# A change to a kernel

A Trainium2 kernel in Tile for eight cores. Each change is traced through the code before it is run; then its result is given, and at the end why.

## The inputs

From the reference program:

~~~python
kernel_name = 'mk_adj_preln_d2_adj_r2_f6cdd2'
_drawn_inputs = setup_float32
def setup_float32(seed: int=0):
    np.random.seed(seed)
    _w = jnp.asarray
    def _rec_inputs():
        import jax
        import jax.numpy as jnp
        _gk = jax.random.key(0)
        x = -0.000929 + 1 * jax.random.normal(jax.random.fold_in(_gk, 1), (8192, 128), jnp.float32)
        _a = jax.random.bernoulli(jax.random.fold_in(_gk, 2), 0.000976562, (8192, 8192))
        _a = jnp.logical_or(_a, jnp.eye(8192, dtype=bool))
        _af = _a.astype(jnp.float32)
        adj = _af
        return (x, adj)
    x, adj = _rec_inputs()
    def _L0_gnn_setup():
        import jax, jax.numpy as jnp
        import numpy as np
        N = 4096
        D = 128
        EPS = 1e-07
        NEG = -1000000000.0
        key = jax.random.key(0)
        kx, ka, kb = jax.random.split(key, 3)
        x = jax.random.normal(kx, (N, D), dtype=jnp.float32)
        adj = jax.random.randint(ka, (N, N), 0, 2).astype(jnp.float32)
        adj = adj.at[jnp.arange(N), jnp.arange(N)].set(1.0)
        beta = jax.random.uniform(kb, (1,), dtype=jnp.float32)
        return {'x': x, 'adj': adj, 'beta': beta}
    _L0_gnn_all = _L0_gnn_setup()
    _L0_gnn_in = {k: v for k, v in _L0_gnn_all.items() if k in ('beta',)}
    del _L0_gnn_all
    def _L1_gnn_setup():
        import jax, jax.numpy as jnp
        import numpy as np
        K = 2
        NEG = -9000000000000000.0
        N, C, CO = (3072, 128, 128)
        def _ln(x, g, b, eps=1e-05):
            m = x.mean(-1, keepdims=True)
            v = ((x - m) ** 2).mean(-1, keepdims=True)
            return (x - m) / jnp.sqrt(v + eps) * g + b
        key = jax.random.key(0)
        ks = jax.random.split(key, 6)
        x = jax.random.normal(ks[0], (N, C), jnp.float32)
        adj = (jax.random.uniform(ks[1], (N, N)) < 0.01).astype(jnp.float32)
        ff0_w = jax.random.normal(ks[2], (K, C, C), jnp.float32) / np.float32(np.sqrt(C))
        ff1_w = jax.random.normal(ks[3], (K, CO, C), jnp.float32) / np.float32(np.sqrt(C))
        attn_w = jax.random.normal(ks[4], (K, 2 * C), jnp.float32) / np.float32(np.sqrt(2 * C))
        return dict(x=x, adj=adj, ff0_w=ff0_w, ff1_w=ff1_w, attn_w=attn_w, g1=jnp.ones((C,), jnp.float32), b1=jnp.zeros((C,), jnp.float32), g2=jnp.ones((C,), jnp.float32), b2=jnp.zeros((C,), jnp.float32))
    _L1_gnn_all = _L1_gnn_setup()
    _L1_gnn_in = {k: v for k, v in _L1_gnn_all.items() if k in ('ff0_w', 'ff1_w', 'attn_w', 'g1', 'b1', 'g2', 'b2')}
    del _L1_gnn_all
    return {'x': x, 'adj': adj, 'L0_gnn_beta': _L0_gnn_in['beta'], 'L1_gnn_ff0_w': _L1_gnn_in['ff0_w'], 'L1_gnn_ff1_w': _L1_gnn_in['ff1_w'], 'L1_gnn_attn_w': _L1_gnn_in['attn_w'], 'L1_gnn_g1': _L1_gnn_in['g1'], 'L1_gnn_b1': _L1_gnn_in['b1'], 'L1_gnn_g2': _L1_gnn_in['g2'], 'L1_gnn_b2': _L1_gnn_in['b2']}
def setup_float32(seed=0):
    import zlib
    import numpy as np
    out = dict(_drawn_inputs(seed))
    spreads = {'L1_gnn_g1': (1.0, 0.2),
     'L1_gnn_b1': (0.0, 0.1),
     'L1_gnn_g2': (1.0, 0.2),
     'L1_gnn_b2': (0.0, 0.1)}
    factors = {}
    for name, (base, spread) in spreads.items():
        noise = np.random.default_rng([zlib.crc32(name.encode()), seed]).standard_normal(out[name].shape)
        drawn = base * np.exp(spread * noise) if base else spread * noise
        out[name] = jnp.asarray(drawn.astype(out[name].dtype))
    for name, factor in factors.items():
        out[name] = (out[name] * factor).astype(out[name].dtype)
    return out
def setup_inputs():
    return {k: jnp.asarray(v).astype(jnp.bfloat16) for k, v in setup_float32(0).items()}
~~~

## The kernel

This version passes the check below. Parts that the changes do not touch are left out, as marked.

~~~python
import numpy as np
import ml_dtypes
import concourse.bass as bass
import concourse.tile as tile
from concourse import mybir
from concourse.kernels.custom_comms.mesh import tile_mesh_allgather_device
BF = mybir.dt.bfloat16
F32 = mybir.dt.float32
I32 = mybir.dt.int32
A = mybir.AluOpType
AF = mybir.ActivationFunctionType
AX = mybir.AxisListType
PSUM = bass.MemoryType.PSUM
GROUPS = [list(range(8))]
N, D, T = 8192, 128, 8
W1C = 130
W2C = 132
def input_shard_spec():
    s = (("core_a", "core_b", "hbm"), None)
    return {"x": s, "adj": s}
def rsqrt(nc, pool, out, in_, add, tag):
    nc.vector.tensor_scalar(out=out, in0=in_, scalar1=add, scalar2=None, op0=A.add)
    nc.scalar.activation(out=out, in_=out, func=AF.Ln)
    nc.scalar.activation(out=out, in_=out, func=AF.Exp, scale=-0.5)
def ln_stats(nc, pool, src, tag):
    st = pool.tile([128, 6], F32, name=tag + "st")
    mv = pool.tile([128, 2], F32, name=tag + "mv")
    rs = pool.tile([128, 1], F32, name=tag + "rs")
    nc.vector.bn_stats(out=st[:], in_=src)
    nc.vector.bn_aggr(out=mv[:], in_=st[:])
    rsqrt(nc, pool, rs[:], mv[:, 1:2], 1e-5, tag)
    return mv[:, 0:1], rs[:]
class K:
    pass
def load_consts(tc, nc, pool, tp, psum, ins, k):
    w0 = tp.tile([128, 2, 128], BF, name="w0")
    w1 = tp.tile([128, 2, 128], BF, name="w1")
    nc.gpsimd.dma_start(out=w0[:], in_=ins["L1_gnn_ff0_w"][:, :, :].rearrange("k o c -> o k c"))
    nc.gpsimd.dma_start(out=w1[:], in_=ins["L1_gnn_ff1_w"][:, :, :].rearrange("k o c -> o k c"))
    raw = tp.tile([8, 128], BF, name="raw")
    nc.gpsimd.dma_start(out=raw[0:4, :], in_=ins["L1_gnn_attn_w"][:, :].rearrange("k (s c) -> (k s) c", s=2))
    for i, nm in enumerate(("g1", "b1", "g2", "b2")):
        nc.gpsimd.dma_start(out=raw[4 + i:5 + i, :], in_=ins["L1_gnn_" + nm][:].unsqueeze(0))
    pc = psum.tile([128, 512], F32, name="po")
    nc.tensor.matmul(out=pc[:, 0:8], lhsT=raw[:, :], rhs=k.ident[0:8, 0:8], start=True, stop=True)
    col = tp.tile([128, 8], BF, name="col")
    colf = tp.tile([128, 8], F32, name="colf")
    nc.vector.tensor_copy(out=col[:], in_=pc[:, 0:8])
    nc.vector.tensor_copy(out=colf[:], in_=pc[:, 0:8])
    ones = tp.tile([128, 128], BF, name="ones")
    nc.vector.memset(ones[:], 1.0)
    k.onerow = pool.tile([1, 128], BF, name="onerow")
    nc.vector.memset(k.onerow[:], 1.0)
    bb1 = tp.tile([128, 2, 128], BF, name="bb1")
    nc.vector.tensor_scalar(out=bb1[:, 0, :], in0=ones[:], scalar1=colf[:, 5:6], scalar2=None, op0=A.mult)
    nc.vector.tensor_scalar(out=bb1[:, 1, :], in0=ones[:], scalar1=colf[:, 7:8], scalar2=None, op0=A.mult)
    k.w0g = pool.tile([128, 2, 129], BF, name="w0g")
    k.w1g = pool.tile([128, 2, 128], BF, name="w1g")
    k.c0 = pool.tile([128, 2, 128], F32, name="c0")
    k.c1 = pool.tile([128, 2, 128], F32, name="c1")
    for src, dst, cst, g, which in ((w0, k.w0g, k.c0, 4, 0), (w1, k.w1g, k.c1, 6, 1)):
        pw = psum.tile([128, 512], F32, name="po")
        for h in range(2):
            nc.tensor.matmul(out=pw[:, 128 * h:128 * h + 128], lhsT=src[:, h, :], rhs=k.ident, start=True, stop=True)
        pw2 = pw[:, 0:256].rearrange("p (h c) -> p h c", h=2)
        wt = tp.tile([128, 2, 128], BF, name="wt%d" % which)
        nc.vector.tensor_copy(out=wt[:], in_=pw2)
        nc.vector.tensor_scalar(out=dst[:, :, 0:128], in0=pw2, scalar1=colf[:, g:g + 1], scalar2=None, op0=A.mult)
        pb = psum.tile([128, 512], F32, name="po")
        nc.tensor.matmul(out=pb[:, 0:256], lhsT=bb1[:, which, :], rhs=wt[:].rearrange("p h c -> p (h c)"), start=True, stop=True)
        nc.vector.tensor_copy(out=cst[:], in_=pb[:, 0:256].rearrange("p (h c) -> p h c", h=2))
    pv = psum.tile([128, 512], F32, name="po")
    for h in range(2):
        nc.tensor.matmul(out=pv[:, 2 * h:2 * h + 2], lhsT=w0[:, h, :], rhs=col[:, 2 * h:2 * h + 2], start=True, stop=True)
    vraw = tp.tile([128, 5], BF, name="vraw")
    k.v = pool.tile([128, 5], BF, name="v")
    vf = tp.tile([128, 5], F32, name="vf")
# ... lines 78 to 81 left out
    inv = tp.tile([128, 128], BF, name="inv")
    nc.vector.memset(inv[:], 1.0 / 128)
    pq = psum.tile([128, 512], F32, name="po")
    nc.tensor.matmul(out=pq[:, 0:256], lhsT=k.ident[:, 127:128].to_broadcast([128, 128]), rhs=k.w0g[:, :, 0:128], start=True, stop=True)
    nc.tensor.matmul(out=pq[:, 256:261], lhsT=inv[:], rhs=k.v[:], start=True, stop=True)
    nc.vector.tensor_tensor(out=k.w0g[:, :, 0:128], in0=k.w0g[:, :, 0:128], in1=pq[:, 0:256].rearrange("p (h c) -> p h c", h=2), op=A.subtract)
    nc.vector.tensor_tensor(out=k.v[:], in0=k.v[:], in1=pq[:, 256:261], op=A.subtract)
    for h in range(2):
        nc.vector.tensor_copy(out=k.w0g[:, h, 128:129], in_=k.ident[:, 127:128])
    ps = psum.tile([128, 512], F32, name="po")
    nc.tensor.matmul(out=ps[:, 0:5], lhsT=bb1[:, 0, :], rhs=vraw[:], start=True, stop=True)
    k.vb = pool.tile([128, 5], F32, name="vb")
    nc.vector.tensor_copy(out=k.vb[:], in_=ps[:, 0:5])
    k.c1row = pool.tile([1, 2, 128], BF, name="c1row")
    nc.vector.tensor_copy(out=k.c1row[:], in_=k.c1[0:1, :, :])
def stage_a(tc, nc, pool, tp, ins, k):
    k.mine = pool.tile([128, T * W1S], BF, name="mine1")
    m3 = k.mine[:].rearrange("p (t w) -> p t w", t=T)
    st = tp.tile([128, T, 6], F32, name="ast")
    mv = tp.tile([128, T, 2], F32, name="amv")
    rs = tp.tile([128, T], F32, name="ars")
    uu = tp.tile([128, T], F32, name="auu")
    ri = tp.tile([128, T], F32, name="ari")
    u = k.hown[:, :, 0:128]
    k.n = pool.tile([128, T], F32, name="nrm")
    for t in range(T):
        nc.vector.bn_stats(out=st[:, t, :], in_=k.x[:, t, :])
    for t in range(T):
        nc.vector.bn_aggr(out=mv[:, t, :], in_=st[:, t, :])
    for t in range(T):
        nc.vector.tensor_scalar(out=u[:, t, :], in0=k.x[:, t, :], scalar1=mv[:, t, 0:1], scalar2=0.0, op0=A.subtract, op1=A.max)
    for t in range(T):
        nc.scalar.activation(out=m3[:, t, 0:128], in_=u[:, t, :], func=AF.Square, accum_out=uu[:, t:t + 1])
    nc.vector.tensor_scalar(out=rs[:], in0=mv[:, :, 1], scalar1=1e-5, scalar2=None, op0=A.add)
    nc.vector.tensor_scalar(out=uu[:], in0=uu[:], scalar1=1e-30, scalar2=None, op0=A.max)
    nc.scalar.activation(out=rs[:], in_=rs[:], func=AF.Ln)
    nc.scalar.activation(out=uu[:], in_=uu[:], func=AF.Ln)
    nc.scalar.activation(out=ri[:], in_=uu[:], func=AF.Exp, scale=-0.5)
    nc.vector.tensor_tensor(out=rs[:], in0=uu[:], in1=rs[:], op=A.subtract)
    nc.scalar.activation(out=k.n[:], in_=rs[:], func=AF.Exp, scale=0.5)
    nc.vector.tensor_copy(out=m3[:, :, 128], in_=k.n[:])
    nc.vector.tensor_tensor(out=m3[:, :, 129], in0=k.n[:], in1=m3[:, :, 128], op=A.subtract)
    for t in range(T):
        nc.vector.tensor_scalar(out=m3[:, t, 0:128], in0=u[:, t, :], scalar1=ri[:, t:t + 1], scalar2=None, op0=A.mult)
def dense(tc, nc, ins, k, every1, own_out):
    adj = ins["adj"]
    pid = nc.partition_id()
    with tc.tile_pool(name="dp", bufs=1) as dp, tc.tile_pool(name="dq", bufs=1, space=PSUM) as dq:
        Am = dp.tile([128, N], BF, name="dA")
        h2o = dp.tile([128, T * 128], BF, name="dh2")
        x1o = dp.tile([128, T * 128], F32, name="dx1")
        sto = dp.tile([128, T * 4], F32, name="dst")
        mine2 = dp.tile([128, T * W2C], BF, name="dm2")
        e3 = every1[:].rearrange("p c (t w) -> p (c t) w", w=W1C)
        S = dp.tile([128, N], F32, name="dS")
        E = dp.tile([128, N], BF, name="dE")
        ET = dp.tile([128, 512], BF, name="dET")
        hT = dp.tile([128, N], BF, name="dhT")
        hi = dp.tile([128, 128], BF, name="dhi")
        hiT = dp.tile([128, 128], BF, name="dhiT")
        mx = dp.tile([128, 16], F32, name="dmx")
        nmx = dp.tile([128, 1], F32, name="dnmx")
        dn = dp.tile([128, 16], F32, name="ddn")
        den = dp.tile([128, 1], F32, name="dden")
        ni = dp.tile([128, 1], F32, name="dni")
        w = dp.tile([128, 512], F32, name="dw")
        am = dp.tile([128, 512], F32, name="dam")
        tmp = dp.tile([128, 128], F32, name="dtmp")
        x1 = dp.tile([128, 128], F32, name="dx")
        hb = dp.tile([128, 128], BF, name="dhb")
        xh = dp.tile([128, 128], BF, name="dxh")
        row = dp.tile([128, W2C], BF, name="drow")
        sf = dp.tile([128, 4], F32, name="dsf")
        pS = [dq.tile([128, 512], F32, name="dpS%d" % i) for i in range(2)]
        pN = dq.tile([128, 512], F32, name="dpN")
        pT = dq.tile([128, 512], F32, name="dpT")
        pV = dq.tile([128, 512], F32, name="dpV")
        pE = dq.tile([128, 512], F32, name="dpE")
# ... lines 160 to 176 left out
        with tc.tile_pool(name="dv", bufs=1) as dv:
            V = dv.tile([128, 64, 128], BF, name="dV")
# ... lines 179 to 183 left out
            nall = dv.tile([128, 64], F32, name="dnall")
# ... lines 185 to 226 left out
        with tc.tile_pool(name="dw", bufs=1) as dw:
            every2 = dw.tile([128, 8, T * W2C], BF, name="dev2")
            tile_mesh_allgather_device(tc, every2[:], mine2[:], "R p f -> S p R f", replica_groups=GROUPS)
            f3 = every2[:].rearrange("p c (t w) -> p (c t) w", w=W2C)
            with tc.For_i(0, T, 1) as t:
# ... lines 232 to 237 left out
                for h in range(2):
# ... lines 239 to 251 left out
                    nc.vector.tensor_scalar(out=hb[:], in0=pV[:, 0:128], scalar1=den[:], scalar2=None, op0=A.mult)
                    nc.tensor.matmul(out=pE[:, 0:128], lhsT=hb[:], rhs=k.ident, start=True, stop=True)
                    nc.vector.tensor_copy(out=xh[:], in_=pE[:, 0:128])
                    nc.tensor.matmul(out=pE[:, 0:128], lhsT=xh[:], rhs=k.w0g[:, h, 0:128], start=True, stop=True)
# ... lines 256 to 258 left out
                    nc.vector.tensor_scalar(out=hb[:], in0=tmp[:], scalar1=m, scalar2=r, op0=A.subtract, op1=A.mult)
                    nc.tensor.matmul(out=pE[:, 0:128], lhsT=hb[:], rhs=k.ident, start=True, stop=True)
                    nc.vector.tensor_copy(out=xh[:], in_=pE[:, 0:128])
                    nc.tensor.matmul(out=pE[:, 0:128], lhsT=xh[:], rhs=k.w1g[:, h, :], start=True, stop=True)
# ... lines 263 to 269 left out
AQ = 6
W1S = W1C
W2S = 132
WIN = 40
SR = 104
NG = 17
U16 = mybir.dt.int16
def sparse_consts(tc, nc, pool, tp, t1, ins, k):
    k.beta = pool.tile([128, 1], F32, name="beta")
    bb = tp.tile([128, 1], BF, name="betab")
    nc.sync.dma_start(out=bb[:], in_=ins["L0_gnn_beta"][:].unsqueeze(0).to_broadcast([128, 1]))
    nc.vector.tensor_copy(out=k.beta[:], in_=bb[:])
    bf = ml_dtypes.bfloat16
    i = np.arange(128)
    packed = np.zeros((128, 17), np.float32)
    packed[i, i % 16] = 2.0 ** (i // 16)
    packed[:, 16] = 1.0
    tri = (i[:, None] <= i[None, :]).astype(np.float32)
    dsc = np.diag(2.0 ** (i // 16))
    iota = np.concatenate([40 - np.arange(40), 1 + np.arange(40)])
    cat = np.concatenate([packed, tri, dsc, np.eye(128), np.broadcast_to(iota, (128, 80))], axis=1).astype(bf)
    tab = nc.inline_tensor(cat)
    k.cat = pool.tile([128, cat.shape[1]], BF, name="cat")
    nc.sync.dma_start(out=k.cat[:], in_=tab[:, :])
    k.packed = k.cat[:, 0:17]
    k.tri = k.cat[:, 17:145]
    k.dsc = k.cat[:, 145:273]
    k.ident = k.cat[:, 273:401]
    k.iota = k.cat[:, 401:481]
    bm = np.concatenate([np.broadcast_to((1 << (i // 16)).reshape(1, 128), (128, 128)), np.diag(1 << (i // 16))], axis=1).astype(np.int16)
    bt = nc.inline_tensor(bm)
    k.imask = t1.tile([128, 256], U16, name="imask")
    nc.gpsimd.dma_start(out=k.imask[:], in_=bt[:, :])
    k.bitm = k.imask[:, 0:128].rearrange("p (a b) -> p a b", a=8)
    k.eyem = k.imask[:, 128:256]
    no = np.ones((8, 8, 2, 32), np.float32)
    for c in range(8):
        for t in range(8):
            b = 8 * c + t
            no[c, t, b % 2, b // 2] = 0.0
    nt = nc.inline_tensor(no.reshape(8, 512).astype(bf))
    k.notown = t1.tile([128, T, 64], BF, name="notown")
    nc.gpsimd.dma_start(out=k.notown[:].rearrange("p t b -> p (t b)"), in_=nt[bass.ds(k.pid, 1), :].to_broadcast([128, 512]))
    k.eps = pool.tile([128, 1], F32, name="epsc")
    nc.gpsimd.memset(k.eps[:], 1e-5)
    k.nab = pool.tile([128, 1], F32, name="nab")
    nc.vector.tensor_scalar(out=k.nab[:], in0=k.beta[:], scalar1=-1.0, scalar2=None, op0=A.mult)
    nc.vector.tensor_tensor(out=k.nab[:], in0=k.nab[:], in1=k.beta[:], op=A.min)
def selcols(t, k, m, z):
    o = (32 * t + m) * SR + 64 * z
    return k.sel[:, o:o + 64]
def gather(nc, t, k, out, g, rhs):
    for z in range(2):
        for hf in range(2):
            m = 2 * g + hf
            nc.tensor.matmul(out=out[64 * hf:64 * hf + 64, :], lhsT=selcols(t, k, m, z), rhs=rhs(2 * m + z), start=z == 0, stop=z == 1, tile_position=(0, 64 * hf), skip_group_check=True)
def own_pairs(tc, nc, tp, psum, k):
    for c in range(2):
        pa = psum.tile([128, 512], F32, name="po")
        for q in range(4):
            nc.tensor.matmul(out=pa[:, 128 * q:128 * q + 128], lhsT=k.hiT[:, 4 * c + q, :], rhs=k.hiTb[:, 4 * c + q, :], start=True, stop=True)
        nc.scalar.activation(out=k.Eown[:, 4 * c:4 * c + 4, :], in_=pa[:].rearrange("p (t i) -> p t i", t=4), func=AF.Exp)
        pd = psum.tile([128, 512], F32, name="po")
        for q in range(4):
            nc.tensor.matmul(out=pd[:, 128 * q:128 * q + 128], lhsT=k.adg[:, 4 * c + q, :], rhs=k.dsc, start=True, stop=True)
        mo = k.M[:, 4 * c:4 * c + 4, 16, :]
        nc.vector.tensor_copy(out=mo, in_=pd[:].rearrange("p (t i) -> p t i", t=4))
        nc.vector.tensor_tensor(out=k.Eown[:, 4 * c:4 * c + 4, :], in0=k.Eown[:, 4 * c:4 * c + 4, :], in1=mo, op=A.mult)
        nc.vector.tensor_tensor(out=mo, in0=mo, in1=k.eyem.unsqueeze(1).to_broadcast([128, 4, 128]), op=A.max)
def front(tc, nc, t, k, fp, aq, pw, pf, adj):
    wsb = k.wp.tile([128, 64, 17], BF, name="wsb")
    for qd in range(4):
        a = []
        for e in range(2):
            a.append(aq.tile([128, 1024], BF, name="aq"))
            o = 2048 * qd + 1024 * e
            nc.sync.dma_start(out=a[e][:], in_=adj[t * 128:t * 128 + 128, o:o + 1024])
        p = pw.tile([128, 512], F32, name="pw")
        for b in range(16):
            nc.tensor.matmul(out=p[:, 17 * b:17 * b + 17], lhsT=a[b // 8][:, 128 * (b % 8):128 * (b % 8) + 128], rhs=k.packed, start=True, stop=True)
        nc.scalar.activation(out=wsb[:, 16 * qd:16 * qd + 16, :], in_=p[:, 0:272].rearrange("p (b w) -> p b w", w=17), func=AF.Copy)
        yield
    af = k.act[:, t, :]
    nc.vector.scalar_tensor_tensor(out=af.rearrange("p (z m) -> p z m", z=2), in0=wsb[:, :, 16].rearrange("p (m z) -> p z m", z=2), scalar=0.0,
                                   in1=k.notown[:, t, :].rearrange("p (z m) -> p z m", z=2), op0=A.is_gt, op1=A.mult)
    pp = pw.tile([128, 512], F32, name="pw")
    nc.tensor.matmul(out=pp[:, 0:64], lhsT=k.tri, rhs=af, start=True, stop=True)
    posm = fp.tile([128, 64], BF, name="posm")
    nc.vector.tensor_tensor(out=posm[:], in0=pp[:, 0:64], in1=af, op=A.mult)
    px = k.pxp.tile([128, 64, 40], BF, name="px")
    nc.gpsimd.tensor_copy(out=px[:].rearrange("p (m z) s -> p z m s", z=2), in_=posm[:].rearrange("p (z m) -> p z m", z=2).unsqueeze(3).to_broadcast([128, 2, 32, 40]))
    sel = k.sel[:, t * 32 * SR:(t + 1) * 32 * SR].rearrange("p (m r) -> p m r", r=SR)[:, :, 24:104]
    nc.vector.tensor_tensor(out=sel, in0=px[:].rearrange("p (m z) s -> p m (z s)", z=2), in1=k.iota.unsqueeze(1).to_broadcast([128, 32, 80]), op=A.is_equal)
    yield
    pg = pf.tile([128, 512], F32, name="pf")
    for g in range(16):
        gather(nc, t, k, pg[:, 16 * g:16 * g + 16], g, lambda b: wsb[:, b, 0:16])
    gw = fp.tile([128, 16, 16], U16, name="gw")
    nc.vector.tensor_copy(out=gw[:], in_=pg[:, 0:256].rearrange("p (g w) -> p g w", w=16))
    nc.vector.tensor_tensor(out=k.M[:, t, 0:16, :].rearrange("p g (k w) -> p g k w", w=16), in0=gw[:].unsqueeze(2).to_broadcast([128, 16, 8, 16]),
                            in1=k.bitm.unsqueeze(1).to_broadcast([128, 16, 8, 16]), op=A.bitwise_and)
    yield
PIECES = ((0, 3), (3, 3), (6, 3), (9, 3), (12, 2), (14, 2))
def scale_values(nc, V, Vn, ns, c):
    gs = slice(8 * c, 8 * c + 8)
    nc.gpsimd.tensor_tensor(out=ns[:, gs], in0=V[:, gs, 128], in1=V[:, gs, 129], op=A.add)
    nc.gpsimd.tensor_tensor(out=Vn[:, gs, 0:128], in0=V[:, gs, 0:128], in1=ns[:, gs].unsqueeze(2).to_broadcast([128, 8, 128]), op=A.mult)
def layer0(tc, nc, t, k, bp, pb, pm, e3):
    V = bp.tile([128, 16, W1S], BF, name="V")
    Vn = k.Vn[t % 2]
    GT = k.gtp.tile([128, 2048], BF, name="GT")
    E = bp.tile([128, 16, 128], BF, name="E")
    ns = bp.tile([128, 16], F32, name="ns")
    for g0, ng in PIECES:
        pv = pb.tile([128, 512], F32, name="pb")
        for g in range(g0, g0 + ng):
            o = W1S * (g - g0)
            gather(nc, t, k, pv[:, o:o + W1S], g, lambda b: e3[:, b, :])
        nc.scalar.activation(out=V[:, g0:g0 + ng, :], in_=pv[:, 0:W1S * ng].rearrange("p (g d) -> p g d", d=W1S), func=AF.Copy)
        if g0 == 12:
            scale_values(nc, V, Vn, ns, 0)
        elif g0 == 14:
            scale_values(nc, V, Vn, ns, 1)
        yield
    for pc in range(4):
        pg = pb.tile([128, 512], F32, name="pb")
        for q in range(4):
            nc.tensor.matmul(out=pg[:, 128 * q:128 * q + 128], lhsT=V[:, 4 * pc + q, 0:128], rhs=k.ident, start=True, stop=True)
        if pc == 3:
            nc.vector.tensor_copy(out=GT[:, 512 * pc:512 * pc + 512], in_=pg[:])
        else:
            nc.scalar.activation(out=GT[:, 512 * pc:512 * pc + 512], in_=pg[:], func=AF.Copy)
        yield
    for pc in range(4):
        pS = pb.tile([128, 512], F32, name="pb")
        for q in range(4):
            g = 4 * pc + q
            nc.tensor.matmul(out=pS[:, 128 * q:128 * q + 128], lhsT=GT[:, 128 * g:128 * g + 128], rhs=k.hiTb[:, t, :], start=True, stop=True)
        nc.scalar.activation(out=E[:, 4 * pc:4 * pc + 4, :], in_=pS[:].rearrange("p (g i) -> p g i", i=128), func=AF.Exp)
        if pc % 2:
            gs = slice(4 * pc - 4, 4 * pc + 4)
            nc.vector.tensor_tensor(out=E[:, gs, :], in0=E[:, gs, :], in1=k.M[:, t, gs, :], op=A.mult)
        yield
    po = pm.tile([128, 512], F32, name="po")
    nc.tensor.matmul(out=po[:, 0:129], lhsT=k.Eown[:, t, :], rhs=k.hown[:, t, :], start=True, stop=False)
    for g in range(16):
        nc.tensor.matmul(out=po[:, 0:129], lhsT=E[:, g, :], rhs=Vn[:, g, :], start=False, stop=g == 15)
    rd = bp.tile([128, 1], F32, name="rd")
    nc.vector.tensor_copy(out=k.den0[:, t:t + 1], in_=po[:, 128:129])
    nc.vector.reciprocal(out=rd[:], in_=po[:, 128:129])
    x1 = k.x1[:, t, :]
    nc.vector.scalar_tensor_tensor(out=x1, in0=po[:, 0:128], scalar=rd[:], in1=k.x[:, t, :], op0=A.mult, op1=A.add)
    st = bp.tile([128, 6], F32, name="st")
    mv = bp.tile([128, 2], F32, name="mv")
    mv2 = bp.tile([128, 2], F32, name="mv2")
    l1 = bp.tile([128, 4], F32, name="l1")
    u = bp.tile([128, 128], BF, name="u")
    nc.vector.bn_stats(out=st[:], in_=x1)
    nc.vector.bn_aggr(out=mv[:], in_=st[:])
    nc.vector.tensor_scalar(out=u[:], in0=x1, scalar1=mv[:, 0:1], scalar2=0.0, op0=A.subtract, op1=A.max)
    nc.scalar.activation(out=l1[:, 0:1], in_=mv[:, 1:2], func=AF.Ln, bias=k.eps[:])
    yield
    nc.tensor.matmul(out=po[:, 129:257], lhsT=u[:], rhs=k.ident, start=True, stop=True)
    nc.vector.bn_stats(out=st[:], in_=u[:])
    nc.vector.bn_aggr(out=mv2[:], in_=st[:])
    nc.scalar.activation(out=l1[:, 2:3], in_=l1[:, 0:1], func=AF.Exp, scale=-1.0)
    nc.scalar.activation(out=l1[:, 1:2], in_=l1[:, 0:1], func=AF.Exp, scale=-0.5)
    uT = bp.tile([128, 128], BF, name="uT")
    nc.scalar.activation(out=uT[:], in_=po[:, 129:257], func=AF.Copy)
    nc.scalar.activation(out=l1[:, 3:4], in_=mv2[:, 1:2], func=AF.Ln, bias=k.eps[:], scale=l1[:, 2:3])
    nc.scalar.activation(out=l1[:, 3:4], in_=l1[:, 3:4], func=AF.Exp, scale=-0.5)
    yield
    nc.tensor.matmul(out=po[:, 257:262], lhsT=uT[:], rhs=k.v[:], start=True, stop=True)
    nc.vector.tensor_tensor(out=l1[:, 3:4], in0=l1[:, 3:4], in1=l1[:, 1:2], op=A.mult)
    row = k.mine2[:, t, :]
    s4 = k.s4[:, t, :]
    nc.vector.scalar_tensor_tensor(out=s4, in0=po[:, 257:262], scalar=l1[:, 3:4], in1=k.vb[:], op0=A.mult, op1=A.add)
    tz = s4[:, 0:4].rearrange("p (h z) -> p z h", z=2)
    dx = bp.tile([128, 2], F32, name="dx")
    nc.scalar.activation(out=dx[:], in_=s4[:, 1:5:3], func=AF.Exp, scale=0.01)
    nc.scalar.activation(out=row[:, 128:130], in_=tz[:, 1, :], func=AF.Exp, scale=0.99)
    nc.scalar.activation(out=k.rcol[:, t, :], in_=tz[:, 0, :], func=AF.Exp, scale=-0.99)
    nc.vector.tensor_copy(out=row[:, 127:131:3], in_=dx[:])
    nc.vector.tensor_tensor(out=l1[:, 3:4], in0=l1[:, 3:4], in1=dx[:, 0:1], op=A.mult)
    nc.vector.tensor_scalar(out=row[:, 0:127], in0=u[:, 0:127], scalar1=mv2[:, 0:1], scalar2=l1[:, 3:4], op0=A.subtract, op1=A.mult)
    nc.gpsimd.tensor_scalar(out=k.h2[:, t, :], in0=u[:], scalar1=l1[:, 1:2], scalar2=None, op0=A.mult)
    yield
def rows_r(tc, nc, k, t, pm):
    pr = pm.tile([128, 512], F32, name="pz")
    for h in range(2):
        nc.tensor.matmul(out=pr[:, 128 * h:128 * h + 128], lhsT=k.rcol[:, t, h:h + 1].to_broadcast([128, 128]), rhs=k.ident, start=True, stop=True)
    nc.scalar.activation(out=k.rb[:, t, :, :], in_=pr[:, 0:256].rearrange("p (h i) -> p h i", h=2), func=AF.Copy)
def layer1(tc, nc, t, k, bp, pb, pm, pzp, f3):
    V = bp.tile([128, NG, W2S], BF, name="V2")
    for g0, ng in PIECES:
        pv = pb.tile([128, 512], F32, name="pb")
        for g in range(g0, g0 + ng):
            o = 131 * (g - g0)
            gather(nc, t, k, pv[:, o:o + 131], g, lambda b: f3[:, b, 0:131])
        nc.scalar.activation(out=V[:, g0:g0 + ng, 0:131], in_=pv[:, 0:131 * ng].rearrange("p (g d) -> p g d", d=131), func=AF.Copy)
    nc.gpsimd.tensor_copy(out=V[:, 16, :], in_=k.mine2[:, t, :])
    hc = bp.tile([128, 2, 128], BF, name="hc")
    qe = [bp.tile([128, NG, 128], BF, name="qe%d" % h) for h in range(2)]
    W = bp.tile([128, NG, 2, 128], BF, name="W")
    M1 = bp.tile([128, NG, 128], BF, name="M1")
# ... lines 475 to 481 left out
    att = bp.tile([128, 2, 128], F32, name="att")
    mv = bp.tile([128, 2, 2], F32, name="mv")
    rd = bp.tile([128, 2], F32, name="rd")
    st = bp.tile([128, 2, 6], F32, name="st")
    rs = bp.tile([128, 2], F32, name="rs")
    z = bp.tile([128, 2, 128], BF, name="z")
    zT = bp.tile([128, 2, 128], BF, name="zT")
    po = pm.tile([128, 512], F32, name="po")
    py = pm.tile([128, 512], F32, name="pd")
    pz = pzp.tile([128, 512], F32, name="pz")
    oT = bp.tile([128, 2, 128], BF, name="oT")
# ... lines 493 to 512 left out
    e = bp.tile([128, 2, 128], F32, name="e")
    y = bp.tile([128, 2, 128], F32, name="y")
# ... lines 515 to 521 left out
def flags(tc, nc, k, pool, psum):
    mx = pool.tile([128, 8], F32, name="fmx")
    f1 = pool.tile([128, 8], F32, name="ff")
    pr = pool.tile([128, T, 32], F32, name="fpair")
    ng = pool.tile([128, T * 5], F32, name="fneg")
    ones = pool.tile([128, 128], BF, name="fones")
    nc.vector.memset(ones[:], 1.0)
    pc = psum.tile([128, 512], F32, name="pz")
    nc.tensor.matmul(out=pc[:], lhsT=ones[:], rhs=k.act[:].rearrange("p t b -> p (t b)"), start=True, stop=True)
    cnt = pool.tile([128, T, 64], BF, name="fcnt")
# ... lines 532 to 544 left out
def kernel(tc, ins, outs):
# ... lines 546 to 549 left out
    with tc.tile_pool(name="per", bufs=1) as pool:
        k.fl = pool.tile([128, 1], F32, name="fl")
        flg = pool.tile([1, 1], I32, name="flg")
        k.send = [pool.tile([128, 258 if i == 0 else 256], BF, name="send%d" % i) for i in range(4)]
        fs = pool.tile([128, 1], BF, name="fs")
        onec = pool.tile([128, 1], BF, name="onec")
        nc.gpsimd.memset(onec[:], 1.0)
        with tc.tile_pool(name="mid", bufs=1) as mid:
            k.sel = mid.tile([128, T * 32 * SR + 24], BF, name="sel")
            k.M = mid.tile([128, T, NG, 128], U16, name="M")
            k.act = mid.tile([128, T, 64], BF, name="act")
            k.x1 = mid.tile([128, T, 128], F32, name="x1")
            k.h2 = mid.tile([128, T, 128], BF, name="h2")
            k.s4 = mid.tile([128, T, 5], F32, name="s4")
            k.den0 = mid.tile([128, T], F32, name="den0")
            k.rcol = mid.tile([128, T, 2], BF, name="rcol")
            k.mine2 = mid.tile([128, T, W2S], BF, name="mine2")
            with tc.tile_pool(name="t1", bufs=1) as t1, tc.tile_pool(name="fp", bufs=2) as fp, tc.tile_pool(name="wp", bufs=3) as k.wp, \
                    tc.tile_pool(name="aq", bufs=AQ) as aq, tc.tile_pool(name="pxp", bufs=1) as k.pxp, tc.tile_pool(name="tp", bufs=1) as tp, \
                    tc.tile_pool(name="pw", bufs=2, space=PSUM) as pw, tc.tile_pool(name="pf", bufs=1, space=PSUM) as pf, \
                    tc.tile_pool(name="pm", bufs=2, space=PSUM) as pm:
                k.hiT = t1.tile([128, T, 128], BF, name="hiT")
                k.Eown = t1.tile([128, T, 128], BF, name="Eown")
                k.hiTb = t1.tile([128, T, 128], BF, name="hiTb")
                k.hown = t1.tile([128, T, 129], BF, name="hown")
                k.adg = t1.tile([128, T, 128], BF, name="adg")
                every1 = t1.tile([128, 8, T * W1S], BF, name="every1")
                nc.vector.memset(k.sel[:, 0:T * 32 * SR].rearrange("p (q r) -> p q r", r=SR)[:, :, 0:24], 0.0)
                nc.vector.memset(k.sel[:, T * 32 * SR:T * 32 * SR + 24], 0.0)
                k.Vn = [t1.tile([128, 16, 129], BF, name="Vn%d" % i) for i in range(2)]
                for v in k.Vn:
                    nc.vector.memset(v[:, :, 128:129], 1.0)
                nc.gpsimd.memset(k.mine2[:, :, 131:132], 0.0)
                k.pid = nc.partition_id()
                k.x = pool.tile([128, T, 128], BF, name="x")
                xr = ins["x"][:, :].rearrange("(t p) d -> p t d", p=128)
                nc.sync.dma_start(out=k.x[:, 0:4, :], in_=xr[:, 0:4, :])
                nc.sync.dma_start(out=k.x[:, 4:8, :], in_=xr[:, 4:8, :])
                sparse_consts(tc, nc, pool, tp, t1, ins, k)
                for t in range(T):
                    nc.gpsimd.dma_start(out=k.adg[:, t, :], in_=ins["adj"][t * 128:t * 128 + 128, bass.ds(k.pid * 1024 + t * 128, 128)])
                stage_a(tc, nc, pool, tp, ins, k)
                tile_mesh_allgather_device(tc, every1[:], k.mine[:], "R p f -> S p R f", replica_groups=GROUPS)
                with tc.tile_pool(name="bp", bufs=2) as bp, tc.tile_pool(name="gtp", bufs=2) as k.gtp, tc.tile_pool(name="pb", bufs=3, space=PSUM) as pb, \
                        tc.manual_schedule(engines={mybir.EngineType.PE}):
                    e3 = every1[:].rearrange("p c (t w) -> p (c t) w", w=W1S)
                    F = [front(tc, nc, t, k, fp, aq, pw, pf, ins["adj"]) for t in range(T)]
                    L = [layer0(tc, nc, t, k, bp, pb, pm, e3) for t in range(T)]
                    def run(gens, t, n=1):
                        if 0 <= t < T:
                            for _ in range(n):
                                next(gens[t])
                    m3 = k.mine[:].rearrange("p (t w) -> p t w", t=T)
                    run(F, 0, 5)
                    for c in range(2):
                        pt = pm.tile([128, 512], F32, name="po")
                        for q in range(4):
                            nc.tensor.matmul(out=pt[:, 128 * q:128 * q + 128], lhsT=m3[:, 4 * c + q, 0:128], rhs=k.ident, start=True, stop=True)
                        p4 = pt[:].rearrange("p (t i) -> p t i", t=4)
                        nc.vector.tensor_copy(out=k.hiT[:, 4 * c:4 * c + 4, :], in_=p4)
                        nc.scalar.activation(out=k.hiTb[:, 4 * c:4 * c + 4, :], in_=p4, func=AF.Copy, scale=k.beta[:])
                    run(F, 1, 3)
                    own_pairs(tc, nc, tp, pm, k)
                    nc.gpsimd.memset(k.hown[:, :, 128:129], 1.0)
                    for t in range(T):
                        nc.scalar.activation(out=k.hown[:, t, 0:128], in_=m3[:, t, 0:128], func=AF.Copy, scale=k.n[:, t:t + 1])
                    load_consts(tc, nc, pool, tp, pm, ins, k)
                    for t in range(-1, T):
                        run(L, t + 1, 6)
                        run(F, t + 1, 1)
                        run(L, t, 1)
                        if t < 0:
                            run(L, 0, 8)
                            run(F, 1, 2)
                            run(F, 2, 5)
                            continue
                        for q in range(4):
                            run(L, t + 1, 1)
                            if q % 2:
                                run(F, t + 3, 1)
                        run(L, t, 1)
                        for q in range(4):
                            run(L, t + 1, 1)
                            if q % 2:
                                run(F, t + 3, 1)
                        run(L, t, 1)
                        run(F, t + 3, 1)
            with tc.tile_pool(name="t2", bufs=1) as t2, tc.tile_pool(name="cp", bufs=2) as bp, \
                    tc.tile_pool(name="pm2", bufs=1, space=PSUM) as pm, tc.tile_pool(name="pz2", bufs=2, space=PSUM) as pzp, tc.tile_pool(name="pb2", bufs=4, space=PSUM) as pb:
                every2 = t2.tile([128, 8, T * W2S], BF, name="every2")
                k.rb = t2.tile([128, T, 2, 128], BF, name="rb")
# ... lines 641 to 644 left out
                with tc.tile_pool(name="flp", bufs=1) as flp:
# ... lines 646 to 648 left out
                with tc.tile_pool(name="ev", bufs=2) as ev:
                    for t in range(T):
                        layer1(tc, nc, t, k, bp, pb, pm, pzp, f3)
                        if t % 2 == 0:
                            continue
                        w = 258 if t == 1 else 256
                        every = ev.tile([128, 8, w], BF, name="every3")
                        tile_mesh_allgather_device(tc, every[:], k.send[t // 2][:], "R p f -> S p R f", replica_groups=GROUPS)
# ... lines 657 to 660 left out
        with tc.tile_pool(name="pfl", bufs=1, space=PSUM) as pf:
            pfl = pf.tile([128, 512], F32, name="pfl")
# ... lines 663 to 665 left out
        with tc.If(fl > 0):
            with tc.tile_pool(name="fb", bufs=1) as fb:
                own_out = pool.tile([128, T * 128], BF, name="own_out")
                again = fb.tile([128, 8, T * W1C], BF, name="again")
                tile_mesh_allgather_device(tc, again[:], k.mine[:], "R p f -> S p R f", replica_groups=GROUPS)
                dense(tc, nc, ins, k, again, own_out)
            with tc.tile_pool(name="fo", bufs=1) as fo:
                every = fo.tile([128, 8, T * 128], BF, name="every4")
# ... lines 674 to 677 left out
~~~

## The check

Each version is built for the chip and then run in the instruction-level simulator with its race detector on. The run must end, and the outputs must be finite and agree with the reference within bounds. A version can fail by a data race, a semaphore race, a deadlock, NaN or inf, wrong values, a read of memory that it has not written, or a refusal by the build. The simulator fills memory that was never written with NaN and refuses most reads of bytes that still belong to an earlier tile. Tile gives a tile its slot at its first write; tiles of one tag take their slots in the order in which the code first writes them, while other ready work may be reordered; a deadlock over slots is found when the kernel is built.

## Change 1, to the kernel above

~~~diff
--- before.py
+++ after.py
@@ -41,6 +41,7 @@
     nc.gpsimd.dma_start(out=raw[0:4, :], in_=ins["L1_gnn_attn_w"][:, :].rearrange("k (s c) -> (k s) c", s=2))
     for i, nm in enumerate(("g1", "b1", "g2", "b2")):
         nc.gpsimd.dma_start(out=raw[4 + i:5 + i, :], in_=ins["L1_gnn_" + nm][:].unsqueeze(0))
+    yield
     pc = psum.tile([128, 512], F32, name="po")
     nc.tensor.matmul(out=pc[:, 0:8], lhsT=raw[:, :], rhs=k.ident[0:8, 0:8], start=True, stop=True)
     col = tp.tile([128, 8], BF, name="col")
@@ -59,6 +60,7 @@
     k.c0 = pool.tile([128, 2, 128], F32, name="c0")
     k.c1 = pool.tile([128, 2, 128], F32, name="c1")
     for src, dst, cst, g, which in ((w0, k.w0g, k.c0, 4, 0), (w1, k.w1g, k.c1, 6, 1)):
+        yield
         pw = psum.tile([128, 512], F32, name="po")
         for h in range(2):
             nc.tensor.matmul(out=pw[:, 128 * h:128 * h + 128], lhsT=src[:, h, :], rhs=k.ident, start=True, stop=True)
@@ -69,6 +71,7 @@
         pb = psum.tile([128, 512], F32, name="po")
         nc.tensor.matmul(out=pb[:, 0:256], lhsT=bb1[:, which, :], rhs=wt[:].rearrange("p h c -> p (h c)"), start=True, stop=True)
         nc.vector.tensor_copy(out=cst[:], in_=pb[:, 0:256].rearrange("p (h c) -> p h c", h=2))
+    yield
     pv = psum.tile([128, 512], F32, name="po")
     for h in range(2):
         nc.tensor.matmul(out=pv[:, 2 * h:2 * h + 2], lhsT=w0[:, h, :], rhs=col[:, 2 * h:2 * h + 2], start=True, stop=True)
@@ -81,6 +84,7 @@
     nc.vector.tensor_scalar(out=k.v[:], in0=vf[:], scalar1=colf[:, 4:5], scalar2=None, op0=A.mult)
     inv = tp.tile([128, 128], BF, name="inv")
     nc.vector.memset(inv[:], 1.0 / 128)
+    yield
     pq = psum.tile([128, 512], F32, name="po")
     nc.tensor.matmul(out=pq[:, 0:256], lhsT=k.ident[:, 127:128].to_broadcast([128, 128]), rhs=k.w0g[:, :, 0:128], start=True, stop=True)
     nc.tensor.matmul(out=pq[:, 256:261], lhsT=inv[:], rhs=k.v[:], start=True, stop=True)
@@ -94,6 +98,7 @@
     nc.vector.tensor_copy(out=k.vb[:], in_=ps[:, 0:5])
     k.c1row = pool.tile([1, 2, 128], BF, name="c1row")
     nc.vector.tensor_copy(out=k.c1row[:], in_=k.c1[0:1, :, :])
+    yield
 def stage_a(tc, nc, pool, tp, ins, k):
     k.mine = pool.tile([128, T * W1S], BF, name="mine1")
     m3 = k.mine[:].rearrange("p (t w) -> p t w", t=T)
@@ -267,7 +272,7 @@
                     nc.vector.tensor_scalar(out=tmp[:], in0=tmp[:], scalar1=-1.0, scalar2=0.5, op0=A.add, op1=A.mult)
                     nc.vector.tensor_tensor(out=x1[:], in0=x1[:], in1=tmp[:], op=A.add)
                 nc.vector.tensor_copy(out=own_out[:, bass.ds(t * 128, 128)], in_=x1[:])
-AQ = 6
+AQ = 8
 W1S = W1C
 W2S = 132
 WIN = 40
@@ -336,6 +341,7 @@
         nc.vector.tensor_copy(out=mo, in_=pd[:].rearrange("p (t i) -> p t i", t=4))
         nc.vector.tensor_tensor(out=k.Eown[:, 4 * c:4 * c + 4, :], in0=k.Eown[:, 4 * c:4 * c + 4, :], in1=mo, op=A.mult)
         nc.vector.tensor_tensor(out=mo, in0=mo, in1=k.eyem.unsqueeze(1).to_broadcast([128, 4, 128]), op=A.max)
+        yield
 def front(tc, nc, t, k, fp, aq, pw, pf, adj):
     wsb = k.wp.tile([128, 64, 17], BF, name="wsb")
     for qd in range(4):
@@ -352,12 +358,15 @@
     af = k.act[:, t, :]
     nc.vector.scalar_tensor_tensor(out=af.rearrange("p (z m) -> p z m", z=2), in0=wsb[:, :, 16].rearrange("p (m z) -> p z m", z=2), scalar=0.0,
                                    in1=k.notown[:, t, :].rearrange("p (z m) -> p z m", z=2), op0=A.is_gt, op1=A.mult)
+    yield
     pp = pw.tile([128, 512], F32, name="pw")
     nc.tensor.matmul(out=pp[:, 0:64], lhsT=k.tri, rhs=af, start=True, stop=True)
     posm = fp.tile([128, 64], BF, name="posm")
     nc.vector.tensor_tensor(out=posm[:], in0=pp[:, 0:64], in1=af, op=A.mult)
+    yield
     px = k.pxp.tile([128, 64, 40], BF, name="px")
     nc.gpsimd.tensor_copy(out=px[:].rearrange("p (m z) s -> p z m s", z=2), in_=posm[:].rearrange("p (z m) -> p z m", z=2).unsqueeze(3).to_broadcast([128, 2, 32, 40]))
+    yield
     sel = k.sel[:, t * 32 * SR:(t + 1) * 32 * SR].rearrange("p (m r) -> p m r", r=SR)[:, :, 24:104]
     nc.vector.tensor_tensor(out=sel, in0=px[:].rearrange("p (m z) s -> p m (z s)", z=2), in1=k.iota.unsqueeze(1).to_broadcast([128, 32, 80]), op=A.is_equal)
     yield
@@ -366,9 +375,11 @@
         gather(nc, t, k, pg[:, 16 * g:16 * g + 16], g, lambda b: wsb[:, b, 0:16])
     gw = fp.tile([128, 16, 16], U16, name="gw")
     nc.vector.tensor_copy(out=gw[:], in_=pg[:, 0:256].rearrange("p (g w) -> p g w", w=16))
+    yield
     nc.vector.tensor_tensor(out=k.M[:, t, 0:16, :].rearrange("p g (k w) -> p g k w", w=16), in0=gw[:].unsqueeze(2).to_broadcast([128, 16, 8, 16]),
                             in1=k.bitm.unsqueeze(1).to_broadcast([128, 16, 8, 16]), op=A.bitwise_and)
     yield
+MANUAL = {mybir.EngineType.PE, mybir.EngineType.DVE, mybir.EngineType.Activation, mybir.EngineType.Pool}
 PIECES = ((0, 3), (3, 3), (6, 3), (9, 3), (12, 2), (14, 2))
 def scale_values(nc, V, Vn, ns, c):
     gs = slice(8 * c, 8 * c + 8)
@@ -386,19 +397,15 @@
             o = W1S * (g - g0)
             gather(nc, t, k, pv[:, o:o + W1S], g, lambda b: e3[:, b, :])
         nc.scalar.activation(out=V[:, g0:g0 + ng, :], in_=pv[:, 0:W1S * ng].rearrange("p (g d) -> p g d", d=W1S), func=AF.Copy)
-        if g0 == 12:
-            scale_values(nc, V, Vn, ns, 0)
-        elif g0 == 14:
-            scale_values(nc, V, Vn, ns, 1)
+        yield
+    for c in range(2):
+        scale_values(nc, V, Vn, ns, c)
         yield
     for pc in range(4):
         pg = pb.tile([128, 512], F32, name="pb")
         for q in range(4):
             nc.tensor.matmul(out=pg[:, 128 * q:128 * q + 128], lhsT=V[:, 4 * pc + q, 0:128], rhs=k.ident, start=True, stop=True)
-        if pc == 3:
-            nc.vector.tensor_copy(out=GT[:, 512 * pc:512 * pc + 512], in_=pg[:])
-        else:
-            nc.scalar.activation(out=GT[:, 512 * pc:512 * pc + 512], in_=pg[:], func=AF.Copy)
+        nc.scalar.activation(out=GT[:, 512 * pc:512 * pc + 512], in_=pg[:], func=AF.Copy)
         yield
     for pc in range(4):
         pS = pb.tile([128, 512], F32, name="pb")
@@ -406,10 +413,11 @@
             g = 4 * pc + q
             nc.tensor.matmul(out=pS[:, 128 * q:128 * q + 128], lhsT=GT[:, 128 * g:128 * g + 128], rhs=k.hiTb[:, t, :], start=True, stop=True)
         nc.scalar.activation(out=E[:, 4 * pc:4 * pc + 4, :], in_=pS[:].rearrange("p (g i) -> p g i", i=128), func=AF.Exp)
+        yield
         if pc % 2:
             gs = slice(4 * pc - 4, 4 * pc + 4)
             nc.vector.tensor_tensor(out=E[:, gs, :], in0=E[:, gs, :], in1=k.M[:, t, gs, :], op=A.mult)
-        yield
+            yield
     po = pm.tile([128, 512], F32, name="po")
     nc.tensor.matmul(out=po[:, 0:129], lhsT=k.Eown[:, t, :], rhs=k.hown[:, t, :], start=True, stop=False)
     for g in range(16):
@@ -427,23 +435,24 @@
     nc.vector.bn_stats(out=st[:], in_=x1)
     nc.vector.bn_aggr(out=mv[:], in_=st[:])
     nc.vector.tensor_scalar(out=u[:], in0=x1, scalar1=mv[:, 0:1], scalar2=0.0, op0=A.subtract, op1=A.max)
-    nc.scalar.activation(out=l1[:, 0:1], in_=mv[:, 1:2], func=AF.Ln, bias=k.eps[:])
-    yield
-    nc.tensor.matmul(out=po[:, 129:257], lhsT=u[:], rhs=k.ident, start=True, stop=True)
     nc.vector.bn_stats(out=st[:], in_=u[:])
     nc.vector.bn_aggr(out=mv2[:], in_=st[:])
+    yield
+    nc.scalar.activation(out=l1[:, 0:1], in_=mv[:, 1:2], func=AF.Ln, bias=k.eps[:])
+    nc.tensor.matmul(out=po[:, 129:257], lhsT=u[:], rhs=k.ident, start=True, stop=True)
     nc.scalar.activation(out=l1[:, 2:3], in_=l1[:, 0:1], func=AF.Exp, scale=-1.0)
     nc.scalar.activation(out=l1[:, 1:2], in_=l1[:, 0:1], func=AF.Exp, scale=-0.5)
     uT = bp.tile([128, 128], BF, name="uT")
     nc.scalar.activation(out=uT[:], in_=po[:, 129:257], func=AF.Copy)
     nc.scalar.activation(out=l1[:, 3:4], in_=mv2[:, 1:2], func=AF.Ln, bias=k.eps[:], scale=l1[:, 2:3])
     nc.scalar.activation(out=l1[:, 3:4], in_=l1[:, 3:4], func=AF.Exp, scale=-0.5)
+    nc.vector.tensor_tensor(out=l1[:, 3:4], in0=l1[:, 3:4], in1=l1[:, 1:2], op=A.mult)
     yield
     nc.tensor.matmul(out=po[:, 257:262], lhsT=uT[:], rhs=k.v[:], start=True, stop=True)
-    nc.vector.tensor_tensor(out=l1[:, 3:4], in0=l1[:, 3:4], in1=l1[:, 1:2], op=A.mult)
     row = k.mine2[:, t, :]
     s4 = k.s4[:, t, :]
     nc.vector.scalar_tensor_tensor(out=s4, in0=po[:, 257:262], scalar=l1[:, 3:4], in1=k.vb[:], op0=A.mult, op1=A.add)
+    yield
     tz = s4[:, 0:4].rearrange("p (h z) -> p z h", z=2)
     dx = bp.tile([128, 2], F32, name="dx")
     nc.scalar.activation(out=dx[:], in_=s4[:, 1:5:3], func=AF.Exp, scale=0.01)
@@ -588,10 +597,11 @@
                 sparse_consts(tc, nc, pool, tp, t1, ins, k)
                 for t in range(T):
                     nc.gpsimd.dma_start(out=k.adg[:, t, :], in_=ins["adj"][t * 128:t * 128 + 128, bass.ds(k.pid * 1024 + t * 128, 128)])
+                lc = load_consts(tc, nc, pool, tp, pm, ins, k)
+                next(lc)
                 stage_a(tc, nc, pool, tp, ins, k)
                 tile_mesh_allgather_device(tc, every1[:], k.mine[:], "R p f -> S p R f", replica_groups=GROUPS)
-                with tc.tile_pool(name="bp", bufs=2) as bp, tc.tile_pool(name="gtp", bufs=2) as k.gtp, tc.tile_pool(name="pb", bufs=3, space=PSUM) as pb, \
-                        tc.manual_schedule(engines={mybir.EngineType.PE}):
+                with tc.tile_pool(name="bp", bufs=2) as bp, tc.tile_pool(name="gtp", bufs=2) as k.gtp, tc.tile_pool(name="pb", bufs=3, space=PSUM) as pb:
                     e3 = every1[:].rearrange("p c (t w) -> p (c t) w", w=W1S)
                     F = [front(tc, nc, t, k, fp, aq, pw, pf, ins["adj"]) for t in range(T)]
                     L = [layer0(tc, nc, t, k, bp, pb, pm, e3) for t in range(T)]
@@ -600,40 +610,50 @@
                             for _ in range(n):
                                 next(gens[t])
                     m3 = k.mine[:].rearrange("p (t w) -> p t w", t=T)
-                    run(F, 0, 5)
-                    for c in range(2):
-                        pt = pm.tile([128, 512], F32, name="po")
-                        for q in range(4):
-                            nc.tensor.matmul(out=pt[:, 128 * q:128 * q + 128], lhsT=m3[:, 4 * c + q, 0:128], rhs=k.ident, start=True, stop=True)
-                        p4 = pt[:].rearrange("p (t i) -> p t i", t=4)
-                        nc.vector.tensor_copy(out=k.hiT[:, 4 * c:4 * c + 4, :], in_=p4)
-                        nc.scalar.activation(out=k.hiTb[:, 4 * c:4 * c + 4, :], in_=p4, func=AF.Copy, scale=k.beta[:])
-                    run(F, 1, 3)
-                    own_pairs(tc, nc, tp, pm, k)
                     nc.gpsimd.memset(k.hown[:, :, 128:129], 1.0)
-                    for t in range(T):
-                        nc.scalar.activation(out=k.hown[:, t, 0:128], in_=m3[:, t, 0:128], func=AF.Copy, scale=k.n[:, t:t + 1])
-                    load_consts(tc, nc, pool, tp, pm, ins, k)
-                    for t in range(-1, T):
-                        run(L, t + 1, 6)
-                        run(F, t + 1, 1)
-                        run(L, t, 1)
-                        if t < 0:
-                            run(L, 0, 8)
-                            run(F, 1, 2)
-                            run(F, 2, 5)
-                            continue
-                        for q in range(4):
+                    run(F, 0, 8)
+                    own = own_pairs(tc, nc, tp, pm, k)
+                    with tc.manual_schedule(engines=MANUAL):
+                        for c in range(2):
+                            pt = pm.tile([128, 512], F32, name="po")
+                            for q in range(4):
+                                nc.tensor.matmul(out=pt[:, 128 * q:128 * q + 128], lhsT=m3[:, 4 * c + q, 0:128], rhs=k.ident, start=True, stop=True)
+                            p4 = pt[:].rearrange("p (t i) -> p t i", t=4)
+                            nc.vector.tensor_copy(out=k.hiT[:, 4 * c:4 * c + 4, :], in_=p4)
+                            nc.scalar.activation(out=k.hiTb[:, 4 * c:4 * c + 4, :], in_=p4, func=AF.Copy, scale=k.beta[:])
+                            next(lc)
+                            next(own)
+                        run(F, 1, 2)
+                        next(lc)
+                        run(F, 1, 1)
+                        for t in range(T):
+                            nc.scalar.activation(out=k.hown[:, t, 0:128], in_=m3[:, t, 0:128], func=AF.Copy, scale=k.n[:, t:t + 1])
+                        next(lc)
+                        next(lc)
+                        for t in range(-1, T):
+                            run(L, t + 1, 6)
                             run(L, t + 1, 1)
-                            if q % 2:
+                            if t >= 0:
+                                run(F, t + 2, 2)
+                            run(L, t + 1, 1)
+                            run(F, t + 1, 1)
+                            run(L, t - 1, 1)
+                            run(F, t + 1, 1)
+                            run(L, t - 1, 1)
+                            run(L, t, 1)
+                            run(L, t + 1, 4)
+                            if t >= 0:
+                                run(F, t + 2, 1)
                                 run(F, t + 3, 1)
-                        run(L, t, 1)
-                        for q in range(4):
-                            run(L, t + 1, 1)
-                            if q % 2:
-                                run(F, t + 3, 1)
-                        run(L, t, 1)
-                        run(F, t + 3, 1)
+                            run(L, t + 1, 6)
+                            if t < 0:
+                                run(F, 1, 5)
+                                run(F, 2, 5)
+                                continue
+                            run(F, t + 3, 1)
+                            run(L, t, 1)
+                            run(F, t + 3, 3)
+                        run(L, T - 1, 2)
             with tc.tile_pool(name="t2", bufs=1) as t2, tc.tile_pool(name="cp", bufs=2) as bp, \
                     tc.tile_pool(name="pm2", bufs=1, space=PSUM) as pm, tc.tile_pool(name="pz2", bufs=2, space=PSUM) as pzp, tc.tile_pool(name="pb2", bufs=4, space=PSUM) as pb:
                 every2 = t2.tile([128, 8, T * W2S], BF, name="every2")
~~~

### Trace

1. The diff, in order.
 - `load_consts` gains six yields and becomes a generator. It uses tag "po" of `pm`.
 - `AQ` goes from 6 to 8, so the "aq" tag has eight 2048-byte slots.
 - `own_pairs` yields once per half.
 - `front` gains yields after `af`, `posm`, `px` and `gw`.
 - `MANUAL` names PE, DVE, Activation and Pool.
 - `layer0` moves `scale_values` after the pieces, sends every `GT` copy to ScalarE, gains yields, and moves the `mv2` statistics, the `Ln` and the `l1` product.
 - `kernel` starts `lc` early, moves the `hown` memset, puts the first eight steps of `F[0]` outside the manual section, and rewrites the interleaving.

2. Generator lengths.
 - `front`: four yields for `qd`, then `af` 5, `posm` 6, `px` 7, `sel` 8, `gw` 9, `M` 10.
 - `layer0`: pieces 6, scale 8, `GT` 12; then E pieces and masks at 13, 14, 15, 16, 17, 18; AV and statistics 19; transpose 20; `s4` 21; row 22.
 - `load_consts`: after the raw DMAs 1, before each weight 2 and 3, before `pv` 4, before `pq` 5, end 6.

3. Are all constants emitted, and does any `next` overrun? `lc` gets one early `next`, two in the c loop, one between the F1 runs, and two before the t loop: six. The last runs through `k.vb` and `k.c1row` to the final yield. `own` gets two, matching its two halves. No StopIteration arises here, and no tail of `load_consts` is left unexecuted.

4. Main loop, first trips.
 - Before it: F0 = 8, F1 = 3.
 - t = -1: L0 reaches 8, F0 reaches 10, L0 goes to 12 and then 18; F1 goes to 8, F2 to 5.
 - t = 0: L1 to 7, F2 to 7, L1 to 8, F1 to 10, L0 to 19, L1 to 12, F2 to 8, F3 to 1, L1 to 18, F3 to 2, L0 to 20, F3 to 5.
 - t = 1: L2 to 7, F3 to 7, L2 to 8, F2 to 9, L0 to 21, F2 to 10, L0 to 22, L1 to 19, and so on.

 The first gather of L(t+1) needs `sel`, front step 8. F0 and F1 have it before the loop or in the t = -1 trip, and F2 gets it in t = 0. The first mask multiply, step 15, needs front step 10, always reached before `run(L, t + 1, 4)`.

5. Last trips. At t = 5, F7 reaches 8 and F8 is skipped by `if 0 <= t < T`. At t = 6, L7 goes to 18, F7 to 10, L5 to 22, L6 to 20. At t = 7, L6 gets 21 and 22, L7 gets 19 and 20. Then `run(L, T - 1, 2)` gives L7 steps 21 and 22. Every `mine2`, `h2`, `s4` and `rcol` row is produced, and no generator is advanced past its end.

6. Can four program-order engines deadlock on a slot? In the order of the code, look for a tag with more live tiles than slots.
 - "po", two slots: `pt`, `pc`, `pa`, `pd`, `pw`, `pb`, `pv`, `pq`, `ps` are each read out before the next yield. The `po` of L(t) lives from step 19 to 21; L0 step 21 in t = 1 precedes L1 step 19. One is live.
 - "px", one slot, lives from 7 to 8: F2 takes it in t = 0 and finishes step 8 before F3 step 7 in t = 1. F1 steps 9 and 10 between them do not use it.
 - "wsb", three slots, lives from 1 to 9: F3 starts in t = 0 after F1 reached 10, so F2 and F3 are live.
 - `posm` and `gw` span one adjacent step each, and `pw`, `pf` and `pb` tiles are read within their step.

 Executing the section in code order therefore never needs a held slot. Each manual queue waits only on instructions earlier in that order, so no cycle forms among them.

7. `bp`, two slots per tag. V lives from 1 to 12, E from 13 to 19. L1's step 13 comes after L0's step 19. `u` and `mv2` live from 19 to 22, and L0 finishes 22 in t = 1 just before L1 begins 19. `Vn[t % 2]` is written in steps 7 and 8 of L(t+2), in trip t+1, after L(t) read it at step 19 in trip t. That closes.

8. F0's first eight steps lie outside the section while F1 lies inside. Could F1 take `pw` before F0? Tags are first written in code order, so F1 follows F0's `pp`. F0's eight steps do not need anything made inside the section. The aq loads are issued from `nc.sync`, which is not in `MANUAL`; a ninth tile waits on the matmuls of the first, earlier in the code.

9. Moved arithmetic. `bn_stats` on `u` now follows `u`'s write directly, reusing `st` after `bn_aggr` read it; Tile's tracking covers the same-engine hazard the Trainium skill describes for VectorE, where a dependent instruction needs a wait. `mv[:, 1:2]` stays intact until the `Ln` in step 20. `l1[:, 1:2]` and the `Exp` into `l1[:, 3:4]` precede the moved product, and step 21 reads the product with `k.v` and `k.vb`, both emitted before the loop. The values are unchanged.

10. Does `scale_values` still feed AV? Both halves now run after all six pieces wrote V and before step 19. The operands are SBUF, legal on Pool. The ScalarE `GT` copy reads PSUM and writes SBUF, also legal. Column 128 of `Vn` keeps its memset.

11. Is `hown` column 128 safe? Its memset moves ahead of F0 but remains in the code before L0's matmul; the ScalarE writes cover columns 0 to 127 only. `own` half c reads `hiT` and `hiTb` tiles 4c to 4c+3, written immediately before `next(own)`.

12. SBUF bytes per partition, from printed tiles, padded to 32.
 - per: 13440 with `own_out`.
 - mid: 53312 + 34816 + 1024 + 4096 + 2048 + 160 + 32 + 32 + 2112 = 97632.
 - t1: 36704; fp 1280; wp 6528; aq 8 x 2048 = 16384; pxp 5120; tp 3840.
 - bp: 2 x 9024 = 18048; gtp 8192.

 Total 207168. The Trainium skill's SBUF page gives 224 KiB less 16 KiB of scratch, about 208 KiB, leaving about 5,700. Omitted `kernel` and `load_consts` lines and any scratch in the all-gather are not counted. PSUM: pw 2, pf 1, pm 2, pb 3, eight banks as before.

13. Weighing. No fault was met. The riskiest new access is the L(t+1) gather reading `k.sel` under a fully fixed order; it is closed by `run(F, t + 2, 1)`, which takes that front to step 8 one trip earlier. The remaining risks are the margin of about 5,700 bytes and the behaviour of manual order on four engines beside an unordered SP queue. The forecast is a pass.

Verdict before the run: it passes the check (chance of passing: 86 in 100).

### Result

The version passed the check.

## Why change 1 passed

A near version read memory that it had not written, or went out of bounds:

~~~text
concourse.bass_interp.WorkerFailure: Worker process crashed during simulation: 2 (exit code 1), 3 (exit code 1), 4 (exit code 1), 5 (exit code 1), 7 (exit code 1), 8 (exit code 1)
Worker 2 raised RuntimeError: Attempt to read data for sbuf tensor sel_110 (id: 14) accessed memory that's partially uninitialized
(The other workers' errors are in this exception's `raised`, and on stderr.)
~~~

From that version to this one:

~~~diff
--- before.py
+++ after.py
@@ -273,5 +273,5 @@
                     nc.vector.tensor_tensor(out=x1[:], in0=x1[:], in1=tmp[:], op=A.add)
                 nc.vector.tensor_copy(out=own_out[:, bass.ds(t * 128, 128)], in_=x1[:])
-AQ = 6
+AQ = 8
 W1S = W1C
 W2S = 132
@@ -612,5 +612,5 @@
                     m3 = k.mine[:].rearrange("p (t w) -> p t w", t=T)
                     nc.gpsimd.memset(k.hown[:, :, 128:129], 1.0)
-                    run(F, 0, 7)
+                    run(F, 0, 8)
                     own = own_pairs(tc, nc, tp, pm, k)
                     with tc.manual_schedule(engines=MANUAL):
~~~

The easiest place to break is the first gather of `L[0]`. `selcols` reads 64-column windows of `k.sel`, of which the memsets fill only columns 0 to 23 of each 104-column block; columns 24 to 103 come from the `is_equal` in `front`, its step 8.

The loop opens with `run(L, t + 1, 6)` at t = -1, so that write must already stand in the code. `run(F, 0, 8)` puts it there. F1 gets it from `run(F, 1, 5)` (3 to 8), and each later front from `run(F, t + 2, 1)` in the trip before its gather.

The near version has `run(F, 0, 7)`, which ends at `px`. L0's eight steps are then emitted before F0's `sel` write, so no earlier write of columns 24 to 103 of those blocks exists for Tile to order the gather behind. The message names `sel_110` and "partially uninitialized", which fits blocks holding only the memset part. It names no instruction, but `k.sel` is read only by the gathers of `front` step 9, `layer0` and `layer1`, and of these only L0's is emitted before its front's step 8. The other changed line, `AQ`, sets only the number of slots for the adjacency loads. F0 would also have ended at step 9, leaving its `k.M` groups 0 to 15 unwritten.

The deciding rule is from the code and the message: a tile's reader must be emitted after its writer.

On a chip. No chip run of this version is shown, and a pass in the simulator leaves that open.

The trace in hindsight. The forecast was right. Steps 2 and 4 decided it: `front` reaches `sel` at step 8, before the first gather, and the generator counts recount correctly. Step 1 is false in "`load_consts` gains six yields": the diff adds five `yield` statements, reached six times because one is in a two-trip loop; step 3's six advances are right. Step 11 is false in "written immediately before `next(own)`": `next(lc)` lies between, harmlessly. Step 13 names `run(F, t + 2, 1)`, which covers fronts 2 to 7; F0 depends on `run(F, 0, 8)`, placed in step 4. Step 12's total, 207168, recounts, but rests on left-out lines for the rest; the pass settles the space margin and the order on four manual engines.

To carry over. When generators are interleaved by hand, count the step that writes each buffer and check that the prologue takes the first generator past it before the first reader is emitted; here one step fewer left columns 24 to 103 of F0's blocks of `k.sel` unwritten when L0 read them.
